# Conditioned RMS-normalised gated feed-forward with ternary down weights and generated adapters

A Trainium2 kernel in raw Bass, and a series of changes to it. Each change is traced through the code, then its result is given.

The kernel treats 32 sequences of 256 rows as 64 tiles of 128 rows, and each engine runs its own program with a loop over 64 steps, the later stages lagging by a few steps. Sync loads the inputs into rotating slots, transposes tiles by DMA and stores results; the tensor engine multiplies in three passes over high and low halves of split operands. Scalar produces most high halves, Gelu and the quantised activations; vector produces most low halves, the gate product, maxima and residuals; gpsimd runs the Newton steps for the reciprocal root after the first sequence, biases and some low halves. Ordering between engines, and between most dependent instructions on one engine, comes from semaphores, with most waits computed from tile and sequence numbers. A tail after each loop handles the last sequences with extra buffers and matmul-based transposes.

## The inputs

The reference program's inputs, by name, type and shape:

~~~text
x: float32 [32, 256, 256]
cond_256: float32 [32, 64]
L0_cond_norm_w: float32 [256, 64]
L0_cond_up_w: float32 [2048, 256]
L0_cond_down_w: float32 [256, 1024]
L1_cond_Wd: float32 [128, 256]
L1_cond_bd: float32 [128]
L1_cond_Wu: float32 [256, 128]
L1_cond_bu: float32 [256]
L1_cond_Wdd: float32 [32768, 64]
L1_cond_bdd: float32 [32768]
L1_cond_Wdu: float32 [32768, 64]
L1_cond_bdu: float32 [32768]
~~~

## The kernel

This version passes the check below. Parts that the changes do not touch are left out, as marked.

~~~python
from contextlib import ExitStack
import concourse.bass as bass
from concourse import mybir
F32 = mybir.dt.float32
F16 = mybir.dt.float16
BF16 = mybir.dt.bfloat16
I32 = mybir.dt.int32
ALU = mybir.AluOpType
ACT = mybir.ActivationFunctionType
AX = mybir.AxisListType
P = 128
B, S, D = 32, 256, 256
C = 64
FF = 1024
BN = 128
TPB = S // P
NT = B * TPB
KD = D // P
JF = FF // P
NC = FF // 512
DELTA_SCALE = 0.1
RMS_EPS = 1e-6
QUANT_EPS = 1e-5
QMAX = 127.0
ROUND = 1.5 * 2.0 ** 23
RSQRT_GUESS = float(0x5F3759DF)
GCH = 16
BCH = 8
CHUNK = GCH * P
NGC = P // GCH
NBK = P // BCH
NGEN = 2 * NGC
GENERATED = 2 * NGEN
POOL_COLS = 1152
POOL_PIECES = 4
U_SCALE = 256.0
W_SCALE = 256.0
C_SCALE = 16.0
A_SCALE = 256.0
XT_SLOTS = 2
XN_SLOTS = 4
QT_SLOTS = 3
AM_SLOTS = 8
# ... lines 44 to 46 left out
AD_SLOTS = 3
OUT_SLOTS = 3
N_SMALL = 6
N_NEWTON = 11
IDLE_FIRST = 8
IDLE_SECOND = 9
LAST_T = NT - 1
LAST_B = B - 1
LAST_ORDER = (1, 0)
HALF = FF // 2
PIECE = HALF // 2
DOWN = 3
def adapter_step(b):
    return max(2 * b + 7, NGEN + 5 + (4 * b + 2) // 3)
ADAPT = [adapter_step(b) for b in range(B)]
def adapter_splits(s):
    return [b for b in range(B) if (min(ADAPT[b] - 2, NT - 4 + b - (B - 4)) if b < LAST_B else NT - 2) == s]
def scales(s):
    return [b for b in range(1, B) if max(2 * b - 2, 1) == s]
def chunk(s, lag):
    return [s - 2 - lag] if 0 <= s - 2 - lag < NGEN else []
def sequences(s, lead):
    return [b for b in range(B) if ADAPT[b] - lead == s]
def outputs(s):
    return sequences(s, -1)
def split_tiles(s):
    return [t for t in range(NT) if max(ADAPT[t // TPB] - 4 + t % TPB, t + DOWN) == s]
def after(engine, semaphore, count):
    if count > 0:
        engine.wait_ge(semaphore, count)
def build(nc, xT, xn, condT, norm_wT, up_wT, down_wT, WdT, bd, WuT, bu, WddT, bddT, WduT, bduT, out):
    with ExitStack() as ctx:
        def sb(name, shape, dt):
            return ctx.enter_context(nc.sbuf_tensor(name, shape, dt))
        def sem(name):
            return ctx.enter_context(nc.semaphore(name))
# ... lines 83 to 133 left out
        bank = [ctx.enter_context(nc.psum_tensor(f"bank{i}", [P, 512], F32)) for i in range(8)]
# ... lines 135 to 194 left out
        x1_done = sem("x1_done")
        x1_hi_done = sem("x1_hi_done")
        x1_lo_done = sem("x1_lo_done")
        x1T_done = [sem(f"x1T_done{i}") for i in range(X1N_SLOTS)]
        ad_hi_done = sem("ad_hi_done")
        ad_done = sem("ad_done")
        mid_full = sem("mid_full")
        relu_done = sem("relu_done")
        last_mid_hi_done = sem("last_mid_hi_done")
        last_mid_done = sem("last_mid_done")
        ident_ready = sem("ident_ready")
        q_turned = sem("q_turned")
        qT_a_done = sem("qT_a_done")
        qT_v_done = sem("qT_v_done")
        low60_done = sem("low60_done")
        x_turned = sem("x_turned")
        x61T_done = sem("x61T_done")
        x62T_done = sem("x62T_done")
        x63T_hi_done = sem("x63T_hi_done")
        x63T_lo_done = sem("x63T_lo_done")
        stored_last = sem("stored_last")
        mid_done = sem("mid_done")
        o_full = sem("o_full")
        outb_done = sem("outb_done")
        out_done = sem("out_done")
        stored = [sem(f"stored{i}") for i in range(OUT_SLOTS)]
        def up_part(part, c, k):
            return part[:, c, k].rearrange("p v f -> p (v f)")
        def slot_count(n, slots):
            return 16 * (n // slots + 1)
# ... lines 225 to 236 left out
        def _(sp):
            def load_x(b):
                after(sp, xs_done, b - XT_SLOTS + 1)
                sp.dma_start(xT_s[:, b % XT_SLOTS], xT[b]).then_inc(ld_xT[b % XT_SLOTS], 16)
                after(sp, x1_done, (b - XN_SLOTS + 1) * TPB)
                sp.dma_start(xn_s[:, b % XN_SLOTS], xn[b]).then_inc(ld_xn[b % XN_SLOTS], 16)
            def load_chunk(q):
                after(sp, w_lo_v, q - 1)
                after(sp, w_lo_p, q - 1)
                src, at = (WddT, q) if q < NGC else (WduT, q - NGC)
                sp.dma_start(stage[:, q % 2, :], src[:, at * CHUNK:(at + 1) * CHUNK]).then_inc(ld_stage[q % 2], 16)
            def transpose_q(t):
                sp.wait_ge(qn_done, t + 1)
                after(sp, y_full, t - QT_SLOTS + 1)
                sp.sem_inc(turn)
                sp.dma_start(qT[:, t % QT_SLOTS], qn[:, t % 2], transpose=True).then_inc(qT_done[t % QT_SLOTS], 16)
            def transpose_x1(t):
                if t < LAST_T - 3:
                    sp.wait_ge(x1_lo_done, t + 1)
                else:
                    sp.wait_ge(x1_hi_done, t + 1)
                    sp.wait_ge(low60_done, 1)
                after(sp, mid_full, t // TPB - X1T_SLOTS + 1)
                sp.sem_inc(turn)
                sp.dma_start(x1T[:, t // TPB % X1T_SLOTS, :, t % TPB], x1n[:, t % X1N_SLOTS].rearrange("p h d -> p (h d)"),
                             transpose=True).then_inc(x1T_done[t % X1N_SLOTS], 16)
            def store(b):
                sp.wait_ge(out_done, b + 1)
                sp.dma_start(out[b], out_s[:, b % OUT_SLOTS]).then_inc(stored[b % OUT_SLOTS], 16)
            def store_last():
                for n, i in enumerate(LAST_ORDER):
# ... lines 268 to 281 left out
            sp.dma_start(bu_row[:], bu.to_broadcast([P, D])).then_inc(ld_small, 16)
            load_chunk(1)
            for s in range(NT):
                for t in split_tiles(s - 1):
                    transpose_x1(t)
                if s >= 1:
                    transpose_q(s - 1)
                for b in sequences(s, -2):
                    store(b)
                if s % TPB == 0 and 2 < s // TPB + 2 < B:
                    load_x(s // TPB + 2)
                for q in chunk(s, -2):
                    if q >= 2:
                        load_chunk(q)
            transpose_x1(LAST_T - 3)
            for b in range(B - 4, LAST_B):
                store(b)
            store_last()
            sp.wait_ge(turn, 2 * NT - 4)
            for i in range(OUT_SLOTS):
                sp.wait_ge(stored[i], 16 * len(range(i, LAST_B, OUT_SLOTS)))
            sp.wait_ge(stored_last, 16 * TPB)
        @block.gpsimd
        def _(pool):
            nc.gpsimd.memset(threehalf[:], 1.5).then_inc(const_ready, 1)
            nc.gpsimd.memset(zero[:], 0.0).then_inc(const_ready, 1)
            nc.gpsimd.memset(cdiag_hi[:], 0.0).then_inc(const_ready, 1)
            nc.gpsimd.memset(cdiag_lo[:], 0.0).then_inc(const_ready, 1)
            nc.gpsimd.memset(ones[:], 1.0).then_inc(const_ready, 1)
            def low_part(q):
                pool.wait_ge(w_hi_p, q + 1)
                piece = POOL_COLS // POOL_PIECES
                for i in range(POOL_PIECES):
                    cols = slice(CHUNK - POOL_COLS + i * piece, CHUNK - POOL_COLS + (i + 1) * piece)
                    ins = nc.gpsimd.tensor_tensor(wsplit[:, q % 2, 1, cols], stage[:, q % 2, cols],
                                                  wsplit[:, q % 2, 0, cols], ALU.subtract)
                ins.then_inc(w_lo_p, 1)
            def rsqrt(b):
                nh, y, tmp = nwt[:, 1], nwt[:, 2], nwt[:, 3]
                pool.wait_ge(guess_done, b * 2 + 2)
                for n in range(3):
                    at = (b - 1) * N_NEWTON + 4 * n
                    if n:
                        pool.wait_ge(newton, at)
                    nc.gpsimd.tensor_tensor(tmp, y, y, ALU.mult).then_inc(newton, 1)
                    pool.wait_ge(newton, at + 1)
                    nc.gpsimd.tensor_tensor(tmp, tmp, nh, ALU.mult).then_inc(newton, 1)
                    pool.wait_ge(newton, at + 2)
                    nc.gpsimd.tensor_tensor(tmp, tmp, threehalf[:], ALU.add).then_inc(newton, 1)
                    pool.wait_ge(newton, at + 3)
                    if n < 2:
                        nc.gpsimd.tensor_tensor(y, y, tmp, ALU.mult).then_inc(newton, 1)
                    else:
                        after(pool, hid_done, (b - XN_SLOTS + 1) * TPB * NC)
                        nc.gpsimd.tensor_tensor(rms[:, b % XN_SLOTS], y, tmp, ALU.mult).then_inc(rms_done, 1)
            def dequantization(t):
                if t == 0:
                    pool.wait_ge(tern_ready, 1)
                pool.wait_ge(amax127_done, t + 1)
                a = amax[:, t % AM_SLOTS]
                nc.gpsimd.tensor_tensor(a[:, 3:4], a[:, 1:2], wsum[:, 1:2], ALU.mult).then_inc(deq_done, 1)
            def adapter_low(b):
                pool.wait_ge(ad_hi_done, b * 2 + 2)
                for w in range(2):
                    src, hi, lo = ad_views(b, w)
                    ins = nc.gpsimd.tensor_tensor(lo, src, hi, ALU.subtract)
                ins.then_inc(ad_done, 1)
            def identity():
                pool.wait_ge(const_ready, 5)
                for out_i in (ident, ident_b):
                    nc.gpsimd.affine_select(out_i[:], ones[:], [[-1, P]], ALU.is_equal, 0.0, base=0, channel_multiplier=1
                                            ).then_inc(ident_ready, 1)
            def residual_low_60():
                pool.wait_ge(x1_hi_done, LAST_T - 2)
                parts = x1n[:, (LAST_T - 3) % X1N_SLOTS]
                nc.gpsimd.tensor_tensor(parts[:, 1], x1[:, (LAST_T - 3) % X1_SLOTS], parts[:, 0], ALU.subtract
                                        ).then_inc(low60_done, 1)
            def output_bias_last():
                for i in LAST_ORDER:
                    pool.wait_ge(x1_done, LAST_T + i)
                    nc.gpsimd.tensor_tensor(late_out[:, i], x1[:, (LAST_T - 1 + i) % X1_SLOTS], bu_row[:], ALU.add
                                            ).then_inc(outb_done, 1)
            def output_bias(b):
                if b == 0:
                    pool.wait_ge(ld_small, 16 * N_SMALL)
                pool.wait_ge(x1_done, b * TPB + TPB)
                after(pool, stored[b % OUT_SLOTS], 16 * (b // OUT_SLOTS))
                for i in range(TPB):
                    nc.gpsimd.tensor_tensor(out_s[:, b % OUT_SLOTS, i], x1[:, (b * TPB + i) % X1_SLOTS], bu_row[:], ALU.add
                                            ).then_inc(outb_done, 1)
            def base_sum():
                pool.wait_ge(ld_small, 16 * N_SMALL)
                nc.gpsimd.tensor_scalar(bias_raw[:], bias_raw[:], DELTA_SCALE, None, ALU.mult).then_inc(base_ready, 1)
                pool.wait_ge(base_ready, 1)
                nc.gpsimd.tensor_tensor(base[:], base[:], bias_raw[:], ALU.add).then_inc(base_ready, 1)
                pool.wait_ge(base_ready, 2)
                nc.gpsimd.tensor_scalar(base[:], base[:], A_SCALE, None, ALU.mult).then_inc(base_ready, 1)
            def middle_low(b):
                pool.wait_ge(relu_done, b * 2 + 2)
                whole, hi, lo = mids(b)
                nc.gpsimd.tensor_tensor(lo, whole, hi, ALU.subtract).then_inc(mid_done, 1)
            for s in range(NT):
                if s == 0:
                    rsqrt(1)
                for b in sequences(s, -1):
                    middle_low(b)
                if s >= 2:
                    dequantization(s - 2)
                for b in sequences(s, 0):
                    output_bias(b)
                if s == 1:
                    base_sum()
                for q in chunk(s, 0):
                    low_part(q)
                for b in scales(s):
                    if b > 1:
                        rsqrt(b)
                for b in adapter_splits(s):
                    adapter_low(b)
                if s == NT - 4:
                    identity()
            dequantization(LAST_T - 1)
            residual_low_60()
            middle_low(B - 4)
            dequantization(LAST_T)
            output_bias(B - 3)
            output_bias(B - 2)
            middle_low(B - 3)
            output_bias_last()
            middle_low(B - 2)
        @block.scalar
        def _(act):
            def high_part(q):
                act.wait_ge(ld_stage[q % 2], slot_count(q, 2))
                after(act, gen_full, 2 * q - 2)
                first, rest = slice(CHUNK - POOL_COLS, CHUNK), slice(0, CHUNK - POOL_COLS)
                nc.scalar.activation(stage[:, q % 2, first], stage[:, q % 2, first], ACT.Copy, scale=W_SCALE
                                     ).then_inc(w_scaled, 1)
                nc.scalar.activation(wsplit[:, q % 2, 0, rest], stage[:, q % 2, rest], ACT.Copy, scale=W_SCALE
                                     ).then_inc(w_hi_v, 1)
                act.wait_ge(w_scaled, q + 1)
                nc.scalar.copy(wsplit[:, q % 2, 0, first], stage[:, q % 2, first]).then_inc(w_hi_p, 1)
            def scaled_high(b):
                act.wait_ge(scale_ready, 1)
                act.wait_ge(ld_xT[b % XT_SLOTS], slot_count(b, XT_SLOTS))
                after(act, u_full, (b - 1) * TPB * NC)
                for k in range(KD):
                    nc.scalar.activation(xs_hi[:, b % 2, k], xT_s[:, b % XT_SLOTS, k], ACT.Copy,
                                         scale=scaleT[:, k, b:b + 1]).then_inc(xs_hi_done, 1)
            def squares(b):
                after(act, sq_done, b * TPB)
                act.wait_ge(ld_xn[b % XN_SLOTS], slot_count(b, XN_SLOTS))
                after(act, ms_done, b - XN_SLOTS + 1)
                for i in range(TPB):
                    nc.scalar.activation(sq_junk[:, i], xn_s[:, b % XN_SLOTS, i], ACT.Square,
                                         accum_out=ssum[:, b % XN_SLOTS, i:i + 1]).then_inc(sq_done, 1)
            def gelu(t, c):
                if c == 0 and t % TPB == 0:
                    act.wait_ge(rms_done, t // TPB + 1)
                after(act, hid_done, (t - 1) * NC + c + 1)
                act.wait_ge(u_full, t * NC + c + 1)
                nc.scalar.activation(gel[:, c], u_gate[c][:], ACT.Gelu,
                                     scale=rms[:, t // TPB % XN_SLOTS, t % TPB:t % TPB + 1]).then_inc(gelu_done, 1)
            def gelu_piece(i):
                after(act, hid_done, LAST_T * NC)
                act.wait_ge(u_full, LAST_T * NC + 2 + i)
                nc.scalar.activation(gel[:, 1, i * PIECE:(i + 1) * PIECE], piece_gate[i][:, 0:PIECE], ACT.Gelu,
                                     scale=rms[:, LAST_B % XN_SLOTS, LAST_T % TPB:LAST_T % TPB + 1]).then_inc(gelu_done, 1)
            def quantize(t):
                act.wait_ge(qscale_done, t + 1)
                part = hid[:, t % 2, 0:HALF] if t == LAST_T else hid[:, t % 2]
                nc.scalar.activation(part, part, ACT.Copy, bias=ROUND,
                                     scale=amax[:, t % AM_SLOTS, 2:3]).then_inc(q_done, 1)
            def quantized(t):
                act.wait_ge(q_done, t + 1)
                if t >= 2:
                    act.wait_ge(qT_done[(t - 2) % QT_SLOTS], slot_count(t - 2, QT_SLOTS))
                cols = slice(0, HALF if t == LAST_T else FF)
                nc.scalar.activation(qn[:, t % 2, cols], hid[:, t % 2, cols], ACT.Copy, bias=-ROUND).then_inc(qn_done, 1)
            def residual_high(t):
                act.wait_ge(x1_done, t + 1)
                if t >= X1N_SLOTS:
                    act.wait_ge(x1T_done[t % X1N_SLOTS], slot_count(t - X1N_SLOTS, X1N_SLOTS))
                nc.scalar.copy(x1n[:, t % X1N_SLOTS, 0], x1[:, t % X1_SLOTS]).then_inc(x1_hi_done, 1)
            def qT_evacuate():
                act.wait_ge(y_full, LAST_T - QT_SLOTS + 1)
                for i in range(2):
                    act.wait_ge(q_turned, 2 * i + 1)
                    nc.scalar.copy(qT[:, LAST_T % QT_SLOTS, 2 * i:2 * i + 2].rearrange("p f q -> p (f q)"),
                                   qT_ps[i][:, 0:2 * P]).then_inc(qT_a_done, 1)
            def x61_evacuate():
                act.wait_ge(mid_full, B - 2 - X1T_SLOTS + 1)
                act.wait_ge(x_turned, 1)
                nc.scalar.copy(x1T[:, (B - 2) % X1T_SLOTS, :, 1], x61_ps[:].rearrange("p (c q) -> p c q", q=P)
                               ).then_inc(x61T_done, 1)
            def x63_hi_evacuate():
                act.wait_ge(mid_full, LAST_B - X1T_SLOTS + 1)
                act.wait_ge(x_turned, 2)
                nc.scalar.copy(x1T[:, LAST_B % X1T_SLOTS, 0:KD, 1],
                               x63_hi_ps[:, 0:KD * P].rearrange("p (c q) -> p c q", q=P)).then_inc(x63T_hi_done, 1)
            def relu_last():
                act.wait_ge(mid_done, B - 2)
                act.wait_ge(o_full, B - 2)
                for n, i in enumerate(LAST_ORDER):
                    cols = slice(i * P, (i + 1) * P)
                    act.wait_ge(mid_full, LAST_B + 1 + n)
                    nc.scalar.activation(late_mid[:, cols], last_mid_ps[i][:, 0:P], ACT.Relu, bias=bd_col[:, 0:1],
                                         scale=1.0 / A_SCALE).then_inc(relu_done, 1)
            def relu(b):
                if b == 0:
                    act.wait_ge(ld_small, 16 * N_SMALL)
                act.wait_ge(mid_full, b + 1)
                if b < B - 3:
                    after(act, mid_done, b)
                    after(act, o_full, b)
                if b == B - 2:
                    act.wait_ge(mid_done, b - 1)
                    act.wait_ge(o_full, b - 1)
                for dst in mids(b)[0:2]:
                    nc.scalar.activation(dst, mid_ps[:, 0:S], ACT.Relu, bias=bd_col[:, 0:1],
                                         scale=1.0 / A_SCALE).then_inc(relu_done, 1)
# ... lines 503 to 505 left out
            nc.scalar.activation(warm[:], zero[:], ACT.Gelu)
            scaled_high(0)
            squares(0)
            for n in range(NC * KD):
                act.wait_ge(ld_up[n], 16)
                nc.scalar.activation(up_part(up_hi, n // KD, n % KD), raw_up[:, n // KD, n % KD], ACT.Copy, scale=U_SCALE
                                     ).then_inc(up_hi_ready, 1)
            for s in range(NT):
                for b in sequences(s, -1):
                    relu(b)
                gelu(s, 0)
                if s == 0:
                    scaled_high(1)
                    squares(1)
                    gelu(0, 1)
                    act.wait_ge(ld_down, 16)
                    nc.scalar.activation(tern[:].rearrange("p j d -> p (j d)"), raw_down, ACT.Abs,
                                         accum_out=wsum[:, 0:1]).then_inc(absum_ready, 1)
                if s >= 1:
                    quantize(s - 1)
                if s < LAST_T:
                    for t in split_tiles(s):
                        residual_high(t)
                if s >= 1:
                    quantized(s - 1)
                if 0 < s < LAST_T:
                    gelu(s, 1)
                for q in chunk(s, 0):
                    high_part(q)
                if s % TPB == 0 and 1 < s // TPB + 1 < B:
                    scaled_high(s // TPB + 1)
                for b in scales(s + 1):
                    if b > 1:
                        squares(b)
            residual_high(LAST_T - 3)
            gelu_piece(0)
            gelu_piece(1)
            relu(B - 4)
            quantize(LAST_T)
            quantized(LAST_T)
            qT_evacuate()
            residual_high(LAST_T - 2)
            residual_high(LAST_T - 1)
            relu(B - 3)
            x61_evacuate()
            x63_hi_evacuate()
            relu(B - 2)
            relu_last()
        @block.vector
        def _(dve):
            dve.wait_ge(scale_full, 1)
            nc.vector.tensor_scalar(scaleT[:], mid_ps[:, 0:KD * B].rearrange("p (k b) -> p k b", k=KD),
                                    1.0, None, ALU.add).then_inc(scale_ready, 1)
# ... lines 559 to 570 left out
            def low_part(q):
                cols = slice(0, CHUNK - POOL_COLS)
                dve.wait_ge(w_hi_v, q + 1)
                nc.vector.scalar_tensor_tensor(out=wsplit[:, q % 2, 1, cols], in0=stage[:, q % 2, cols], scalar=W_SCALE,
                                               in1=wsplit[:, q % 2, 0, cols], op0=ALU.mult, op1=ALU.subtract
                                               ).then_inc(w_lo_v, 1)
            def evacuate(q, n):
                w = q // NGC
                at = (q % NGC * 2 + n) * 2 * BCH
                if q == 0:
                    dve.wait_ge(base_ready, 3)
                dve.wait_ge(gen_full, 2 * q + n + 1)
                nc.vector.scalar_tensor_tensor(
                    out=adapt[:, w, :, at:at + 2 * BCH].rearrange("p b m -> p m b"),
                    in0=gen_ps[(2 * q + n) % 3][:].rearrange("p (m b) -> p m b", b=B),
                    scalar=DELTA_SCALE * A_SCALE / (W_SCALE * C_SCALE),
                    in1=base[:, w, at:at + 2 * BCH].unsqueeze(2).to_broadcast([P, 2 * BCH, B]),
                    op0=ALU.mult, op1=ALU.add).then_inc(gen_done, 1)
            def ternary_first():
                dve.wait_ge(absum_full, 1)
                nc.vector.tensor_scalar(wsum[:, 1:2], sum_ps, 1.0 / (D * FF), QUANT_EPS, ALU.mult, ALU.max
                                        ).then_inc(tern_ready, 1)
                dve.wait_ge(tern_ready, 1)
                nc.vector.reciprocal(wsum[:, 2:3], wsum[:, 1:2]).then_inc(tern_ready, 1)
                dve.wait_ge(tern_ready, 2)
                nc.vector.tensor_scalar(raw_down, raw_down, wsum[:, 2:3], ROUND, ALU.mult, ALU.add
                                        ).then_inc(tern_ready, 1)
# ... lines 598 to 601 left out
            def ternary_third():
                dve.wait_ge(tern_ready, 4)
                nc.vector.tensor_scalar(tern[:].rearrange("p j d -> p (j d)"), raw_down, ROUND, None,
                                        ALU.subtract).then_inc(tern_ready, 1)
            def scaled_low(b):
                dve.wait_ge(xs_hi_done, b * KD + KD)
                for k in range(KD):
                    ins = nc.vector.scalar_tensor_tensor(
                        out=xs_lo[:, b % 2, k], in0=xT_s[:, b % XT_SLOTS, k], scalar=scaleT[:, k, b:b + 1],
                        in1=xs_hi[:, b % 2, k], op0=ALU.mult, op1=ALU.subtract)
                ins.then_inc(xs_done, 1)
            def rsqrt_guess(b):
                dve.wait_ge(sq_done, b * TPB + TPB)
# ... lines 615 to 621 left out
            def gate(t, c):
                dve.wait_ge(gelu_done, t * NC + c + 1)
                if c == 0:
                    after(dve, qn_done, t - 1)
                nc.vector.scalar_tensor_tensor(
                    out=hid[:, t % 2, c * 512:(c + 1) * 512], in0=u_val[c][:],
                    scalar=rms[:, t // TPB % XN_SLOTS, t % TPB:t % TPB + 1], in1=gel[:, c],
                    op0=ALU.mult, op1=ALU.mult).then_inc(hid_done, 1)
# ... lines 630 to 655 left out
            def maximum_first():
                dve.wait_ge(hid_done, LAST_T * NC + 1)
                a = amax[:, LAST_T % AM_SLOTS]
                nc.vector.tensor_reduce(a[:, 0:1], hid[:, LAST_T % 2, 0:HALF], AX.X, ALU.max, apply_absolute_value=True
                                        ).then_inc(amax_done, 1)
                dve.wait_ge(amax_done, LAST_T + 1)
                nc.vector.tensor_scalar(a[:, 0:1], a[:, 0:1], QUANT_EPS, None, ALU.max).then_inc(amax_done, 1)
            def quantize_last():
# ... lines 664 to 674 left out
                nc.vector.tensor_scalar(hid[:, slot, HALF:], hid[:, slot, HALF:], a[:, 2:3], ROUND, ALU.mult, ALU.add
                                        ).then_inc(last_q_done, 1)
                dve.wait_ge(last_q_done, 1)
                dve.wait_ge(qT_done[(LAST_T - 2) % QT_SLOTS], slot_count(LAST_T - 2, QT_SLOTS))
                nc.vector.tensor_scalar(qn[:, slot, HALF:], hid[:, slot, HALF:], ROUND, None, ALU.subtract
                                        ).then_inc(last_qn_done, 1)
            def residual_high_last():
                dve.wait_ge(x1_done, LAST_T + 1)
                dve.wait_ge(x1T_done[LAST_T % X1N_SLOTS], slot_count(LAST_T - X1N_SLOTS, X1N_SLOTS))
                nc.vector.tensor_copy(x1n[:, LAST_T % X1N_SLOTS, 0], x1[:, LAST_T % X1_SLOTS]).then_inc(x1_hi_done, 1)
            def qT_evacuate():
                dve.wait_ge(y_full, LAST_T - QT_SLOTS + 1)
                for i in range(2):
                    dve.wait_ge(q_turned, 2 * i + 2)
                    nc.vector.tensor_copy(qT[:, LAST_T % QT_SLOTS, 4 + 2 * i:6 + 2 * i].rearrange("p f q -> p (f q)"),
                                          qT_ps[2 + i][:, 0:2 * P]).then_inc(qT_v_done, 1)
            def x63_lo_evacuate():
                dve.wait_ge(mid_full, LAST_B - X1T_SLOTS + 1)
                dve.wait_ge(x_turned, 3)
                nc.vector.tensor_copy(x1T[:, LAST_B % X1T_SLOTS, KD:2 * KD, 1],
                                      x63_lo_ps[:, 0:KD * P].rearrange("p (c q) -> p c q", q=P)).then_inc(x63T_lo_done, 1)
            def x62_evacuate():
                dve.wait_ge(x_turned, 4)
# ... lines 698 to 714 left out
            def residual(t):
                dve.wait_ge(y_full, t + 1)
                dve.wait_ge(deq_done, t + 1)
                after(dve, outb_done, t - X1_SLOTS + 1)
                after(dve, x1_lo_done, t - X1_SLOTS + 1)
                nc.vector.scalar_tensor_tensor(
                    out=x1[:, t % X1_SLOTS], in0=(late_y_ps if t == LAST_T - 1 else y_ps)[:, 0:D], scalar=amax[:, t % AM_SLOTS, 3:4],
                    in1=xn_s[:, t // TPB % XN_SLOTS, t % TPB], op0=ALU.mult, op1=ALU.add).then_inc(x1_done, 1)
            def residual_low(t):
                dve.wait_ge(x1_hi_done, NT if t >= LAST_T - 1 else t + 1)
                parts = x1n[:, t % X1N_SLOTS]
                nc.vector.tensor_tensor(parts[:, 1], x1[:, t % X1_SLOTS], parts[:, 0], ALU.subtract
                                        ).then_inc(x1_lo_done, 1)
            def adapter_high(b):
                if b < B - 2:
                    after(dve, o_full, b - AD_SLOTS + 1)
                if b == 0:
                    dve.wait_ge(gen_done, GENERATED)
                for w in range(2):
                    src, hi, _ = ad_views(b, w)
                    nc.vector.tensor_scalar(hi, src, 1.0, None, ALU.mult).then_inc(ad_hi_done, 1)
            def total(b):
                dve.wait_ge(o_full, b + 1)
                dve.wait_ge(outb_done, b * TPB + TPB)
                o = out_s[:, b % OUT_SLOTS].rearrange("p t d -> p (t d)")
                nc.vector.scalar_tensor_tensor(out=o, in0=out_ps[b % 2][:], scalar=1.0 / A_SCALE,
                                               in1=o, op0=ALU.mult, op1=ALU.add).then_inc(out_done, 1)
            def rsqrt_first():
                nh, y, tmp = nwt[:, 1], nwt[:, 2], nwt[:, 3]
                for n in range(3):
# ... lines 745 to 750 left out
                    if n < 2:
                        nc.vector.scalar_tensor_tensor(out=y, in0=tmp, scalar=1.5, in1=y, op0=ALU.add, op1=ALU.mult
                                                       ).then_inc(first_root, 1)
                    else:
                        nc.vector.scalar_tensor_tensor(out=rms[:, 0], in0=tmp, scalar=1.5, in1=y, op0=ALU.add, op1=ALU.mult
                                                       ).then_inc(rms_done, 1)
            scaled_low(0)
            rsqrt_guess(0)
            rsqrt_first()
            for n in range(NC * KD):
                c, k = n // KD, n % KD
                dve.wait_ge(up_hi_ready, n + 1)
                nc.vector.scalar_tensor_tensor(out=up_part(up_lo, c, k), in0=raw_up[:, c, k], scalar=U_SCALE,
                                               in1=up_part(up_hi, c, k), op0=ALU.mult, op1=ALU.subtract
                                               ).then_inc(up_ready, 1)
            for s in range(NT):
                gate(s, 0)
                if s == 0:
                    scaled_low(1)
                    rsqrt_guess(1)
                if s == 2:
                    ternary_second()
                    ternary_third()
                if s >= DOWN:
                    residual(s - DOWN)
                for b in sequences(s, -2):
                    total(b)
                for q in chunk(s, 2):
                    evacuate(q, 0)
                    evacuate(q, 1)
                if s % TPB == 1 and 1 < s // TPB + 1 < B:
                    scaled_low(s // TPB + 1)
                for b in scales(s):
                    if b > 1:
                        rsqrt_guess(b)
                for b in adapter_splits(s):
                    adapter_high(b)
                if s < LAST_T:
                    gate(s, 1)
                    quant_scale(s)
                    if s == 1:
                        ternary_first()
                    for t in split_tiles(s):
                        residual_low(t)
                for q in chunk(s, 0):
                    low_part(q)
            maximum_first()
            gate_piece(0)
            maximum_second()
            gate_piece(1)
            quantize_last()
            residual(LAST_T - 2)
            qT_evacuate()
            residual(LAST_T - 1)
            residual_low(LAST_T - 2)
            residual(LAST_T)
            residual_high_last()
            residual_low(LAST_T)
            residual_low(LAST_T - 1)
            x63_lo_evacuate()
            x62_evacuate()
            total(B - 4)
            total(B - 3)
            split_last()
            total(B - 2)
            total_last()
        @block.tensor
        def _(pe):
            def idle(n):
# ... lines 820 to 824 left out
            for k in range(KD):
                ins = nc.tensor.matmul(mid_ps[:, k * B:(k + 1) * B], normw[:, k * P:(k + 1) * P], cond2[0:C, :],
                                       start=True, stop=True)
            ins.then_inc(scale_full, 1)
            idle(IDLE_SECOND)
            pe.wait_ge(cdiag_ready, 4)
            pe.wait_ge(scale_ready, 1)
            def up(t, c):
                after(pe, gelu_done, (t - 1) * NC + c + 1)
                after(pe, hid_done, (t - 1) * NC + c + 1)
                cols = slice(t % TPB * P, (t % TPB + 1) * P)
                for k in range(KD):
                    passes = ((xs_hi, up_hi), (xs_lo, up_hi), (xs_hi, up_lo))
                    for n, (a, w) in enumerate(passes):
                        if t % TPB == 0 and c == 0 and k == 0 and a is xs_lo:
                            pe.wait_ge(xs_done, t // TPB + 1)
                        if t == 0 and n == 0:
                            pe.wait_ge(up_hi_ready, c * KD + k + 1)
                        if t == 0 and n == 2:
                            pe.wait_ge(up_ready, c * KD + k + 1)
                        for v, dst in enumerate((u_val[c], u_gate[c])):
                            ins = nc.tensor.matmul(dst[:], a[:, t // TPB % 2, k, cols], w[:, c, k, v, :],
                                                   start=(k == 0 and n == 0), stop=(k == KD - 1 and n == 2))
                ins.then_inc(u_full, 1)
            def down(t):
                if t == 0:
                    pe.wait_ge(tern_ready, 5)
                pe.wait_ge(qT_done[t % QT_SLOTS], slot_count(t, QT_SLOTS))
                if t < LAST_T - 1:
                    after(pe, x1_done, t)
                else:
                    pe.wait_ge(out_done, B - 4)
                for f in range(JF):
                    ins = nc.tensor.matmul((late_y_ps if t == LAST_T - 1 else y_ps)[:, 0:D], qT[:, t % QT_SLOTS, f], tern[:, f],
                                           start=(f == 0), stop=(f == JF - 1))
                ins.then_inc(y_full, 1)
            def up_last(i):
                pe.wait_ge(gelu_done, LAST_T * NC + i)
                pe.wait_ge(hid_done, LAST_T * NC + i)
                cols = slice(LAST_T % TPB * P, (LAST_T % TPB + 1) * P)
                for k in range(KD):
                    for n, (a, w) in enumerate(((xs_hi, up_hi), (xs_hi, up_lo), (xs_lo, up_hi))):
                        for v, dst in enumerate((piece_val[i], piece_gate[i])):
                            ins = nc.tensor.matmul(dst[:, 0:PIECE], a[:, LAST_B % 2, k, cols],
                                                   w[:, 1, k, v, i * PIECE:(i + 1) * PIECE],
                                                   start=(k == 0 and n == 0), stop=(k == KD - 1 and n == 2))
                ins.then_inc(u_full, 1)
            def q_transpose():
                pe.wait_ge(ident_ready, 2)
                pe.wait_ge(hid_done, LAST_T * NC + 3)
                pe.wait_ge(qn_done, NT)
                for n, pair in enumerate((0, 2, 1, 3)):
                    if n == 1:
                        pe.wait_ge(last_qn_done, 1)
                    for j in range(2):
                        f = 2 * pair + j
                        ins = nc.tensor.matmul(qT_ps[pair][:, j * P:(j + 1) * P], qn[:, LAST_T % 2, f * P:(f + 1) * P],
                                               ident_b[:], start=True, stop=True)
                    ins.then_inc(q_turned, 1)
            def down_last():
# ... lines 885 to 891 left out
                ins.then_inc(y_full, 1)
            def x_transpose(t, dst, parts):
                for c, part in enumerate(parts):
                    for k in range(KD):
                        at = (c * KD + k) * P
                        ins = nc.tensor.matmul(dst[:, at:at + P], x1n[:, t % X1N_SLOTS, part, k * P:(k + 1) * P], ident[:],
                                               start=True, stop=True)
                ins.then_inc(x_turned, 1)
# ... lines 900 to 912 left out
            def middle(b):
                for i in range(TPB):
# ... lines 915 to 917 left out
                    else:
                        pe.wait_ge(x1T_done[t % X1N_SLOTS], slot_count(t, X1N_SLOTS))
                pe.wait_ge(ad_done, b + 1)
                after(pe, relu_done, b * 2)
# ... lines 922 to 928 left out
                ins.then_inc(mid_full, 1)
            def output(b):
                pe.wait_ge(mid_done, b + 1)
                after(pe, out_done, b - 1)
                if b == B - 3:
                    pe.wait_ge(x1_done, LAST_T)
                (_, m_hi, m_lo), (w_hi, w_lo) = mids(b), ad_parts(b)
                for i in range(TPB):
                    passes = ((m_hi, w_hi), (m_hi, w_lo), (m_lo, w_hi))
                    for n, (a, w) in enumerate(passes):
                        ins = nc.tensor.matmul(out_ps[b % 2][:, i * D:(i + 1) * D], a[:, i * P:(i + 1) * P],
                                               w[:, 1], start=(n == 0), stop=(n == 2))
                ins.then_inc(o_full, 1)
# ... lines 942 to 957 left out
            def output_last():
                w_hi, w_lo = ad_parts(LAST_B)
                for count, i in enumerate(LAST_ORDER):
                    pe.wait_ge(last_mid_done, count + 1)
                    passes = ((late_mid_hi, w_hi), (late_mid_hi, w_lo), (late_mid_lo, w_hi))
                    for n, (a, w) in enumerate(passes):
                        ins = nc.tensor.matmul(last_out_ps[i][:, 0:D], a[:, i * P:(i + 1) * P], w[:, 1],
                                               start=(n == 0), stop=(n == 2))
                    ins.then_inc(o_full, 1)
            for s in range(NT):
                if s % TPB == 0:
                    pe.wait_ge(xs_done, s // TPB + 1)
                up(s, 0)
                if s >= DOWN:
                    down(s - DOWN)
                if s < LAST_T:
                    up(s, 1)
                else:
                    up_last(0)
                    up_last(1)
                if s == 1:
                    pe.wait_ge(absum_ready, 1)
                    nc.tensor.matmul(sum_ps, ones[:], wsum[:, 0:1], start=True, stop=True).then_inc(absum_full, 1)
                for q in chunk(s, 1):
                    generate(q)
                for b in outputs(s):
                    output(b)
                for b in sequences(s, 0):
                    middle(b)
            down(LAST_T - 2)
            middle(B - 3)
            output(B - 4)
            down(LAST_T - 1)
            q_transpose()
            down_last()
            pe.wait_ge(x1_lo_done, LAST_T - 2)
            x_transpose(LAST_T - 2, x61_ps, (0, 1))
            output(B - 3)
            pe.wait_ge(x1_hi_done, NT)
            x_transpose(LAST_T, x63_hi_ps, (0,))
            pe.wait_ge(x1_lo_done, LAST_T - 1)
            x_transpose(LAST_T, x63_lo_ps, (1,))
            pe.wait_ge(x1_lo_done, LAST_T)
            x_transpose(LAST_T - 1, x62_ps, (0, 1))
            middle(B - 2)
            middle_last(1)
            middle_last(0)
            output(B - 2)
            output_last()
def kernel(x, cond_256, L0_cond_norm_w, L0_cond_up_w, L0_cond_down_w, L1_cond_Wd, L1_cond_bd, L1_cond_Wu,
           L1_cond_bu, L1_cond_Wdd, L1_cond_bdd, L1_cond_Wdu, L1_cond_bdu):
    import numpy as np
    import concourse.bacc as bacc
    from concourse.bass_utils import run_bass_kernel_spmd
# ... lines 1012 to 1030 left out
    args = [nc.dram_tensor(f"in_{n}", a.shape, F32, kind="ExternalInput").ap() for n, a in arrays.items()]
    args.append(nc.dram_tensor("out_0", (B, P, TPB, D), F32, kind="ExternalOutput").ap())
# ... lines 1033 to 1036 left out
~~~

## The check

Each version is built for the chip and then run in the instruction-level simulator with its race detector on. The run must end, and the outputs must be finite and agree with the reference within bounds. A version can fail by a data race (a PSUM bank conflict among them), a semaphore race, a deadlock, NaN or inf, wrong values, a read of memory that it has not written, or a refusal by the build. The simulator fills memory that was never written with NaN and refuses most reads of bytes that still belong to an earlier tile.

## Change 1, to the kernel above

~~~diff
--- before.py
+++ after.py
@@ -288,7 +288,7 @@
                     transpose_q(s - 1)
                 for b in sequences(s, -2):
                     store(b)
-                if s % TPB == 0 and 2 < s // TPB + 2 < B:
+                if s % TPB == 0 and s // TPB + 2 < B:
                     load_x(s // TPB + 2)
                 for q in chunk(s, -2):
                     if q >= 2:
@@ -528,15 +528,14 @@
                         residual_high(t)
                 if s >= 1:
                     quantized(s - 1)
-                if 0 < s < LAST_T:
+                if s < LAST_T:
                     gelu(s, 1)
                 for q in chunk(s, 0):
                     high_part(q)
-                if s % TPB == 0 and 1 < s // TPB + 1 < B:
+                if s % TPB == 0 and s // TPB + 1 < B:
                     scaled_high(s // TPB + 1)
                 for b in scales(s + 1):
-                    if b > 1:
-                        squares(b)
+                    squares(b)
             residual_high(LAST_T - 3)
             gelu_piece(0)
             gelu_piece(1)
~~~

The change drops the lower bounds on the sync queue's load_x call and on the scalar loop's gelu(s, 1), scaled_high and squares calls, so these also run at s = 0. Two things are to be checked: whether load_x(2) is issued exactly once over the whole sync program, and whether gelu(0, 1), scaled_high(1) and squares(1) each run exactly once, as counts on gelu_done, xs_hi_done and sq_done assume.

In the kernel the sync loop first calls load_x at s = 2, for b = 3, and reaches b = 4 at s = 4. load_x(4) waits for xs_done at 3, which needs scaled_low(2) and therefore ld_xT[0] at 32, so load_x(2) already stands ahead of the loop. With `s // TPB + 2 < B` it is issued a second time at s = 0.

The lines under `if s == 0:` still call scaled_high(1), squares(1) and gelu(0, 1), and the general calls repeat all three, since scales(1) is [1]. The second gelu(0, 1) writes gel[:, 1] again. Its hid_done count is 0, so `after` skips it, and u_full at 2 was met before the first. Only the ACT.Abs pass lies between, with no wait on gelu_done. The Trainium skill (ScalarE: Activation LUTs) says back-to-back ACTIVATEs overlap, so issue order alone does not order two writes on this engine, and no semaphore wait separates these two writes of gel.

The extra gelu_done also lets gate(1, 0), which waits for 3, pass early. The repeated load is a separate fault; neither gelu waits for it, so scalar reaches its pair regardless.

Verdict: it fails with a data race.

Result: the version failed with a data race.

~~~text
RaceCondition: Single-core race (core 0)
WRITE(gel) without proper synchronization with prior op WRITE(gel) which is Activation instruction #17, but this WRITE is only synchronized with Activation instructions through #11.
Prior Instruction I-2108 : ACT Activation wait:S[u_full]>=2 out=[dt.float32@gel_set+512:[[1024, 128], [1, 512]]] in=[dt.float32@bank3_set:[[512, 128], [1, 512]], 0, dt.float32@rms_set:[[8, 128], [1, 1]], 0] func=ActivationFunctionType.Gelu  update:S[gelu_done]++1
Current Instruction I-2112 : ACT Activation wait:S[u_full]>=2 out=[dt.float32@gel_set+512:[[1024, 128], [1, 512]]] in=[dt.float32@bank3_set:[[512, 128], [1, 512]], 0, dt.float32@rms_set:[[8, 128], [1, 1]], 0] func=ActivationFunctionType.Gelu  update:S[gelu_done]++1
~~~

## Change 2, to the kernel above

~~~diff
--- before.py
+++ after.py
@@ -288,7 +288,7 @@
                     transpose_q(s - 1)
                 for b in sequences(s, -2):
                     store(b)
-                if s % TPB == 0 and 2 < s // TPB + 2 < B:
+                if s % TPB == 0 and s // TPB + 2 < B:
                     load_x(s // TPB + 2)
                 for q in chunk(s, -2):
                     if q >= 2:
~~~

The change drops the lower bound from the condition on the sync queue's load_x call, so that the loop also calls load_x(2) at s = 0. Two things are to be checked: whether ld_xT[0] and ld_xn[2] receive exactly the increments that slot_count assumes for each load, and whether no DMA writes a slot of xT_s or xn_s that scaled_high, scaled_low, squares or residual may still read.

load_x(2) fills slot 0 of xT_s and slot 2 of xn_s. scaled_high(2) waits for ld_xT[0] at 32, and load_x(4) waits for xs_done at 3, which only follows scaled_high(2). The second 16 on ld_xT[0] therefore comes from a load_x(2) ahead of the loop. The call at s = 0 adds 16 more: ld_xT[0] reaches 48, the count scaled_high(4) waits for, and ld_xn[2] reaches 32, the count squares(6) waits for. Both semaphores run one load ahead of their data.

The only wait that the call at s = 0 puts in front of the second transfer is `after(sp, xs_done, b - XT_SLOTS + 1)` with count 1, already met for the first; the x1_done count is -2 and is skipped. Neither ld_xT[0] at 32 nor xs_done at 3 is waited for ahead of it. The second transfer writes xT_s slot 0 while the first may be landing and scaled_high(2) or scaled_low(2) may be reading. The Trainium skill (DMA: Bandwidth & Descriptors) says a later transfer's write may finish before an earlier one's, so the two writes of xT_s are unordered.

Verdict: it fails with a data race.

Result: the version failed with a data race.

~~~text
RaceCondition: Single-core race (core 0)
WRITE(xT_s) without proper synchronization with prior op WRITE(xT_s) that updates ld_xT0 to 32, but this WRITE only waited on ld_xT0 >= 16. Both are SDMA packets (numbered per (queue, engine) ring, over the whole run, in the order their producers registered them): prior is packets on HWDGE queue of SP (qSPDynamicHW) engines 0,1,2,3,4,5,6,7,8,9,10,11,12,13,14,15 (#11 on engine 0); current is packets on HWDGE queue of SP (qSPDynamicHW) engines 0,1,2,3,4,5,6,7,8,9,10,11,12,13,14,15 (#20 on engine 0): same ring (engine 0), but no packet from #11 up to (not including) #20 carries DMB or WB, and a b [cut]
[cut]
~~~

## Change 3, to the kernel above

~~~diff
--- before.py
+++ after.py
@@ -834,13 +834,11 @@
                 after(pe, hid_done, (t - 1) * NC + c + 1)
                 cols = slice(t % TPB * P, (t % TPB + 1) * P)
                 for k in range(KD):
-                    passes = ((xs_hi, up_hi), (xs_lo, up_hi), (xs_hi, up_lo))
+                    passes = ((xs_hi, up_hi), (xs_hi, up_lo), (xs_lo, up_hi))
                     for n, (a, w) in enumerate(passes):
-                        if t % TPB == 0 and c == 0 and k == 0 and a is xs_lo:
-                            pe.wait_ge(xs_done, t // TPB + 1)
                         if t == 0 and n == 0:
                             pe.wait_ge(up_hi_ready, c * KD + k + 1)
-                        if t == 0 and n == 2:
+                        if t == 0 and n == 1:
                             pe.wait_ge(up_ready, c * KD + k + 1)
                         for v, dst in enumerate((u_val[c], u_gate[c])):
                             ins = nc.tensor.matmul(dst[:], a[:, t // TPB % 2, k, cols], w[:, c, k, v, :],
@@ -968,6 +966,9 @@
                 if s % TPB == 0:
                     pe.wait_ge(xs_done, s // TPB + 1)
                 up(s, 0)
+                if s == 1:
+                    pe.wait_ge(absum_ready, 1)
+                    nc.tensor.matmul(sum_ps, ones[:], wsum[:, 0:1], start=True, stop=True).then_inc(absum_full, 1)
                 if s >= DOWN:
                     down(s - DOWN)
                 if s < LAST_T:
@@ -975,9 +976,6 @@
                 else:
                     up_last(0)
                     up_last(1)
-                if s == 1:
-                    pe.wait_ge(absum_ready, 1)
-                    nc.tensor.matmul(sum_ps, ones[:], wsum[:, 0:1], start=True, stop=True).then_inc(absum_full, 1)
                 for q in chunk(s, 1):
                     generate(q)
                 for b in outputs(s):
~~~

The change puts the up_lo pass before the xs_lo pass in up, moves the up_ready wait with it, removes the inner xs_done wait, and issues the sum_ps matmul before up(1, 1). Two things are to be checked: whether every matmul reading xs_lo or up_lo follows a sufficient wait on xs_done or up_ready, and whether absum_ready can arrive, with the bank of sum_ps free, before up(1, 1) is issued.

At even s the tensor loop runs `pe.wait_ge(xs_done, s // TPB + 1)` ahead of up(s, 0), so scaled_low of that sequence is complete before any pass; odd s reads the same sequence. The inner wait repeated this count. up_lo is now read at n = 1, where t == 0 waits for up_ready at counts 1 to 4, one per (c, k) block, and later tiles come behind those waits. `start` stays at n = 0 and `stop` at n = 2. Each operand is read behind its wait.

absum_ready is posted in scalar's s = 0 block, after scaled_high(1), squares(1) and gelu(0, 1), whose only tensor count is u_full at 2, from up(0, 1). Nothing there needs up(1, 1), so the wait returns. `s >= DOWN` is false at s = 1, so the matmul crosses up(1, 1) alone. up fills whole banks of 512 columns through `dst[:]`; the starting kernel wrote sum_ps right behind it with no wait for its readers, so sum_ps lies in another bank. Of the other banks, down and generate first write at s = 3, middle and output later, and mid_ps was read before scale_ready, already awaited, so the bank is free.

Verdict: it passes the check.

Result: the version passed the check.

## Change 4, on top of change 3

~~~diff
--- before.py
+++ after.py
@@ -206,7 +206,8 @@
         q_turned = sem("q_turned")
         qT_a_done = sem("qT_a_done")
         qT_v_done = sem("qT_v_done")
-        low60_done = sem("low60_done")
+        last_x1_hi_done = sem("last_x1_hi_done")
+        late_lo_done = sem("late_lo_done")
         x_turned = sem("x_turned")
         x61T_done = sem("x61T_done")
         x62T_done = sem("x62T_done")
@@ -251,11 +252,10 @@
                 sp.sem_inc(turn)
                 sp.dma_start(qT[:, t % QT_SLOTS], qn[:, t % 2], transpose=True).then_inc(qT_done[t % QT_SLOTS], 16)
             def transpose_x1(t):
-                if t < LAST_T - 3:
+                if t < LAST_T - 4:
                     sp.wait_ge(x1_lo_done, t + 1)
                 else:
-                    sp.wait_ge(x1_hi_done, t + 1)
-                    sp.wait_ge(low60_done, 1)
+                    sp.wait_ge(late_lo_done, t - LAST_T + 5)
                 after(sp, mid_full, t // TPB - X1T_SLOTS + 1)
                 sp.sem_inc(turn)
                 sp.dma_start(x1T[:, t // TPB % X1T_SLOTS, :, t % TPB], x1n[:, t % X1N_SLOTS].rearrange("p h d -> p (h d)"),
@@ -351,11 +351,11 @@
                 for out_i in (ident, ident_b):
                     nc.gpsimd.affine_select(out_i[:], ones[:], [[-1, P]], ALU.is_equal, 0.0, base=0, channel_multiplier=1
                                             ).then_inc(ident_ready, 1)
-            def residual_low_60():
-                pool.wait_ge(x1_hi_done, LAST_T - 2)
-                parts = x1n[:, (LAST_T - 3) % X1N_SLOTS]
-                nc.gpsimd.tensor_tensor(parts[:, 1], x1[:, (LAST_T - 3) % X1_SLOTS], parts[:, 0], ALU.subtract
-                                        ).then_inc(low60_done, 1)
+            def residual_low(t):
+                pool.wait_ge(x1_hi_done, t + 1)
+                parts = x1n[:, t % X1N_SLOTS]
+                nc.gpsimd.tensor_tensor(parts[:, 1], x1[:, t % X1_SLOTS], parts[:, 0], ALU.subtract
+                                        ).then_inc(late_lo_done, 1)
             def output_bias_last():
                 for i in LAST_ORDER:
                     pool.wait_ge(x1_done, LAST_T + i)
@@ -396,19 +396,22 @@
                 for b in scales(s):
                     if b > 1:
                         rsqrt(b)
+                if s == LAST_T - 1:
+                    residual_low(LAST_T - 4)
                 for b in adapter_splits(s):
                     adapter_low(b)
                 if s == NT - 4:
                     identity()
+            output_bias(B - 3)
             dequantization(LAST_T - 1)
-            residual_low_60()
+            residual_low(LAST_T - 3)
             middle_low(B - 4)
             dequantization(LAST_T)
-            output_bias(B - 3)
+            residual_low(LAST_T - 2)
+            middle_low(B - 3)
             output_bias(B - 2)
-            middle_low(B - 3)
+            middle_low(B - 2)
             output_bias_last()
-            middle_low(B - 2)
         @block.scalar
         def _(act):
             def high_part(q):
@@ -526,6 +529,8 @@
                 if s < LAST_T:
                     for t in split_tiles(s):
                         residual_high(t)
+                if s == LAST_T:
+                    gelu_piece(0)
                 if s >= 1:
                     quantized(s - 1)
                 if 0 < s < LAST_T:
@@ -537,16 +542,15 @@
                 for b in scales(s + 1):
                     if b > 1:
                         squares(b)
+            gelu_piece(1)
             residual_high(LAST_T - 3)
-            gelu_piece(0)
-            gelu_piece(1)
             relu(B - 4)
             quantize(LAST_T)
             quantized(LAST_T)
             qT_evacuate()
             residual_high(LAST_T - 2)
+            relu(B - 3)
             residual_high(LAST_T - 1)
-            relu(B - 3)
             x61_evacuate()
             x63_hi_evacuate()
             relu(B - 2)
@@ -681,7 +685,7 @@
             def residual_high_last():
                 dve.wait_ge(x1_done, LAST_T + 1)
                 dve.wait_ge(x1T_done[LAST_T % X1N_SLOTS], slot_count(LAST_T - X1N_SLOTS, X1N_SLOTS))
-                nc.vector.tensor_copy(x1n[:, LAST_T % X1N_SLOTS, 0], x1[:, LAST_T % X1_SLOTS]).then_inc(x1_hi_done, 1)
+                nc.vector.tensor_copy(x1n[:, LAST_T % X1N_SLOTS, 0], x1[:, LAST_T % X1_SLOTS]).then_inc(last_x1_hi_done, 1)
             def qT_evacuate():
                 dve.wait_ge(y_full, LAST_T - QT_SLOTS + 1)
                 for i in range(2):
@@ -721,7 +725,10 @@
                     out=x1[:, t % X1_SLOTS], in0=(late_y_ps if t == LAST_T - 1 else y_ps)[:, 0:D], scalar=amax[:, t % AM_SLOTS, 3:4],
                     in1=xn_s[:, t // TPB % XN_SLOTS, t % TPB], op0=ALU.mult, op1=ALU.add).then_inc(x1_done, 1)
             def residual_low(t):
-                dve.wait_ge(x1_hi_done, NT if t >= LAST_T - 1 else t + 1)
+                if t < LAST_T:
+                    dve.wait_ge(x1_hi_done, t + 1)
+                else:
+                    dve.wait_ge(last_x1_hi_done, 1)
                 parts = x1n[:, t % X1N_SLOTS]
                 nc.vector.tensor_tensor(parts[:, 1], x1[:, t % X1_SLOTS], parts[:, 0], ALU.subtract
                                         ).then_inc(x1_lo_done, 1)
@@ -764,6 +771,8 @@
                                                in1=up_part(up_hi, c, k), op0=ALU.mult, op1=ALU.subtract
                                                ).then_inc(up_ready, 1)
             for s in range(NT):
+                if s == LAST_T:
+                    total(B - 5)
                 gate(s, 0)
                 if s == 0:
                     scaled_low(1)
@@ -773,8 +782,9 @@
                     ternary_third()
                 if s >= DOWN:
                     residual(s - DOWN)
-                for b in sequences(s, -2):
-                    total(b)
+                if s < LAST_T:
+                    for b in sequences(s, -2):
+                        total(b)
                 for q in chunk(s, 2):
                     evacuate(q, 0)
                     evacuate(q, 1)
@@ -791,7 +801,8 @@
                     if s == 1:
                         ternary_first()
                     for t in split_tiles(s):
-                        residual_low(t)
+                        if t < LAST_T - 4:
+                            residual_low(t)
                 for q in chunk(s, 0):
                     low_part(q)
             maximum_first()
@@ -802,7 +813,6 @@
             residual(LAST_T - 2)
             qT_evacuate()
             residual(LAST_T - 1)
-            residual_low(LAST_T - 2)
             residual(LAST_T)
             residual_high_last()
             residual_low(LAST_T)
~~~

The change moves residual_low of tiles LAST_T - 4 and LAST_T - 2 from vector to gpsimd, which already had LAST_T - 3, all three under late_lo_done, signals residual_high_last on last_x1_hi_done, and reorders tail work on three engines. Two things are to be checked: whether gelu_piece(0) can complete before quantized(LAST_T - 1) is issued, and whether the increments left on x1_hi_done and x1_lo_done reach every count waited for and cover the tiles then read.

gelu_piece(0) waits for hid_done at 126 and u_full at 128. up posts 126 for tiles 0 to 62, up(63, 0) the next and up_last(0) the last. Ahead of up_last(0) stands down(60), which needs quantized(60) and x1_done at 60; up_last(0) needs gelu_done and hid_done at 126, both from tile 62. None needs quantized(62), so the piece completes.

x1_lo_done gets 59 increments in vector's loop, then residual_low(LAST_T) and residual_low(LAST_T - 1): 61. These alone meet `pe.wait_ge(x1_lo_done, LAST_T - 2)`. The low half of tile LAST_T - 2 is written by gpsimd under late_lo_done at 3, and no tensor wait names it; sync's waits stop at 2. Vector's residual(LAST_T) waits for deq_done at 64, but dequantization(LAST_T) stands ahead of that subtraction on gpsimd. `x_transpose(LAST_T - 2, x61_ps, (0, 1))` reads x1n unordered.

x1_hi_done also ends at 63 under `pe.wait_ge(x1_hi_done, NT)`, which could never return, but that wait stands behind this transpose on the tensor queue, so the read comes first.

Verdict: it fails with a data race.

Result: the version failed with a data race.

~~~text
RaceCondition: Single-core race (core 0)
READ(x1n) without proper synchronization with prior op WRITE(x1n) which is Pool instruction #671, but this READ is only synchronized with Pool instructions through #670.
Prior Instruction I-2062 :  PL TensorTensor wait:S[x1_hi_done]>=62 out=[dt.float16@x1n_set+768:[[2048, 128], [1, 256]]] in=[dt.float32@x1_set+256:[[5120, 128], [1, 256]], dt.float16@x1n_set+512:[[2048, 128], [1, 256]]] op=AluOpType.subtract  update:S[late_lo_done]++1
Current Instruction I-9240 :  PE Matmult out=[dt.float32@bank0_set+256:[[512, 128], [1, 128]]] in=[dt.float16@ident_set:[[128, 128], [1, 128]], dt.float16@x1n_set+768:[[2048, 128], [1, 128]]] start_tensor_calc=True stop_tensor_calc=True tile_size=(128, 128) tile_position=(0, 0) 
~~~

## Change 5, to the kernel above

~~~diff
--- before.py
+++ after.py
@@ -206,7 +206,7 @@
         q_turned = sem("q_turned")
         qT_a_done = sem("qT_a_done")
         qT_v_done = sem("qT_v_done")
-        low60_done = sem("low60_done")
+        late_lo_done = sem("late_lo_done")
         x_turned = sem("x_turned")
         x61T_done = sem("x61T_done")
         x62T_done = sem("x62T_done")
@@ -251,11 +251,10 @@
                 sp.sem_inc(turn)
                 sp.dma_start(qT[:, t % QT_SLOTS], qn[:, t % 2], transpose=True).then_inc(qT_done[t % QT_SLOTS], 16)
             def transpose_x1(t):
-                if t < LAST_T - 3:
+                if t < LAST_T - 4:
                     sp.wait_ge(x1_lo_done, t + 1)
                 else:
-                    sp.wait_ge(x1_hi_done, t + 1)
-                    sp.wait_ge(low60_done, 1)
+                    sp.wait_ge(late_lo_done, t - LAST_T + 5)
                 after(sp, mid_full, t // TPB - X1T_SLOTS + 1)
                 sp.sem_inc(turn)
                 sp.dma_start(x1T[:, t // TPB % X1T_SLOTS, :, t % TPB], x1n[:, t % X1N_SLOTS].rearrange("p h d -> p (h d)"),
@@ -351,11 +350,11 @@
                 for out_i in (ident, ident_b):
                     nc.gpsimd.affine_select(out_i[:], ones[:], [[-1, P]], ALU.is_equal, 0.0, base=0, channel_multiplier=1
                                             ).then_inc(ident_ready, 1)
-            def residual_low_60():
-                pool.wait_ge(x1_hi_done, LAST_T - 2)
-                parts = x1n[:, (LAST_T - 3) % X1N_SLOTS]
-                nc.gpsimd.tensor_tensor(parts[:, 1], x1[:, (LAST_T - 3) % X1_SLOTS], parts[:, 0], ALU.subtract
-                                        ).then_inc(low60_done, 1)
+            def residual_low(t):
+                pool.wait_ge(x1_hi_done, t + 1)
+                parts = x1n[:, t % X1N_SLOTS]
+                nc.gpsimd.tensor_tensor(parts[:, 1], x1[:, t % X1_SLOTS], parts[:, 0], ALU.subtract
+                                        ).then_inc(late_lo_done, 1)
             def output_bias_last():
                 for i in LAST_ORDER:
                     pool.wait_ge(x1_done, LAST_T + i)
@@ -396,19 +395,22 @@
                 for b in scales(s):
                     if b > 1:
                         rsqrt(b)
+                if s == LAST_T - 1:
+                    residual_low(LAST_T - 4)
                 for b in adapter_splits(s):
                     adapter_low(b)
                 if s == NT - 4:
                     identity()
+            output_bias(B - 3)
             dequantization(LAST_T - 1)
-            residual_low_60()
+            residual_low(LAST_T - 3)
             middle_low(B - 4)
             dequantization(LAST_T)
-            output_bias(B - 3)
+            residual_low(LAST_T - 2)
+            middle_low(B - 3)
             output_bias(B - 2)
-            middle_low(B - 3)
+            middle_low(B - 2)
             output_bias_last()
-            middle_low(B - 2)
         @block.scalar
         def _(act):
             def high_part(q):
@@ -526,6 +528,8 @@
                 if s < LAST_T:
                     for t in split_tiles(s):
                         residual_high(t)
+                if s == LAST_T:
+                    gelu_piece(0)
                 if s >= 1:
                     quantized(s - 1)
                 if 0 < s < LAST_T:
@@ -537,16 +541,15 @@
                 for b in scales(s + 1):
                     if b > 1:
                         squares(b)
+            gelu_piece(1)
             residual_high(LAST_T - 3)
-            gelu_piece(0)
-            gelu_piece(1)
             relu(B - 4)
             quantize(LAST_T)
             quantized(LAST_T)
             qT_evacuate()
             residual_high(LAST_T - 2)
+            relu(B - 3)
             residual_high(LAST_T - 1)
-            relu(B - 3)
             x61_evacuate()
             x63_hi_evacuate()
             relu(B - 2)
@@ -764,6 +767,8 @@
                                                in1=up_part(up_hi, c, k), op0=ALU.mult, op1=ALU.subtract
                                                ).then_inc(up_ready, 1)
             for s in range(NT):
+                if s == LAST_T:
+                    total(B - 5)
                 gate(s, 0)
                 if s == 0:
                     scaled_low(1)
@@ -773,8 +778,9 @@
                     ternary_third()
                 if s >= DOWN:
                     residual(s - DOWN)
-                for b in sequences(s, -2):
-                    total(b)
+                if s < LAST_T:
+                    for b in sequences(s, -2):
+                        total(b)
                 for q in chunk(s, 2):
                     evacuate(q, 0)
                     evacuate(q, 1)
@@ -791,7 +797,8 @@
                     if s == 1:
                         ternary_first()
                     for t in split_tiles(s):
-                        residual_low(t)
+                        if t < LAST_T - 4:
+                            residual_low(t)
                 for q in chunk(s, 0):
                     low_part(q)
             maximum_first()
@@ -802,7 +809,6 @@
             residual(LAST_T - 2)
             qT_evacuate()
             residual(LAST_T - 1)
-            residual_low(LAST_T - 2)
             residual(LAST_T)
             residual_high_last()
             residual_low(LAST_T)
@@ -990,15 +996,15 @@
             down(LAST_T - 1)
             q_transpose()
             down_last()
-            pe.wait_ge(x1_lo_done, LAST_T - 2)
+            pe.wait_ge(late_lo_done, 3)
             x_transpose(LAST_T - 2, x61_ps, (0, 1))
-            output(B - 3)
             pe.wait_ge(x1_hi_done, NT)
             x_transpose(LAST_T, x63_hi_ps, (0,))
-            pe.wait_ge(x1_lo_done, LAST_T - 1)
+            pe.wait_ge(x1_lo_done, LAST_T - 3)
             x_transpose(LAST_T, x63_lo_ps, (1,))
-            pe.wait_ge(x1_lo_done, LAST_T)
+            pe.wait_ge(x1_lo_done, LAST_T - 2)
             x_transpose(LAST_T - 1, x62_ps, (0, 1))
+            output(B - 3)
             middle(B - 2)
             middle_last(1)
             middle_last(0)
~~~

The change moves vector's residual_low for tiles LAST_T - 4 and LAST_T - 2 to gpsimd, which already had LAST_T - 3, all three under late_lo_done, adjusts the tensor engine's waits, and reorders tail work, including output(B - 3). Two things are to be checked: whether x1_hi_done reaching LAST_T - 1 proves that residual_high(LAST_T - 2) has finished before gpsimd reads its tile, and whether the new x1_lo_done counts cover the halves that x_transpose reads.

Scalar's residual_high adds one to x1_hi_done per tile and has added 61 after tile LAST_T - 3. residual_high_last on vector adds one for tile LAST_T. gpsimd's residual_low(LAST_T - 2) waits for LAST_T - 1 = 62. The diff deletes vector's residual_low(LAST_T - 2), whose wait for that same count stood ahead of residual_high_last. The deq_done count of 64 that residual(LAST_T) needs is posted by dequantization(LAST_T), which gpsimd issues ahead of residual_low(LAST_T - 2), so it does not hold vector back behind that wait.

Scalar's 61 plus vector's one can therefore make 62 while residual_high(LAST_T - 2) is still waiting on scalar. The wait can pass on either engine's increment, and gpsimd can subtract a high half that is not written.

x1_lo_done gets 59 increments in vector's loop, the 60th from residual_low(LAST_T) and the 61st from residual_low(LAST_T - 1). The waits for LAST_T - 3 and LAST_T - 2 match these low halves, and late_lo_done at 3 counts all three gpsimd subtractions. The fault is the shared x1_hi_done.

Verdict: it fails with a semaphore race.

Result: the version failed with a semaphore race.

~~~text
SemaphoreRace: DVE (I-5321) increments semaphore 157:x1_hi_done from 63 to 64 and is not ordered after Pool (I-2062)'s wait for it >= 62, which can be met by Activation (I-3563) (incremented it to 62) and also by this update: on hardware the wait may pass after either.
~~~

## Change 6, to the kernel above

~~~diff
--- before.py
+++ after.py
@@ -515,9 +515,6 @@
                     relu(b)
                 gelu(s, 0)
                 if s == 0:
-                    scaled_high(1)
-                    squares(1)
-                    gelu(0, 1)
                     act.wait_ge(ld_down, 16)
                     nc.scalar.activation(tern[:].rearrange("p j d -> p (j d)"), raw_down, ACT.Abs,
                                          accum_out=wsum[:, 0:1]).then_inc(absum_ready, 1)
@@ -528,15 +525,14 @@
                         residual_high(t)
                 if s >= 1:
                     quantized(s - 1)
-                if 0 < s < LAST_T:
+                if s < LAST_T:
                     gelu(s, 1)
                 for q in chunk(s, 0):
                     high_part(q)
-                if s % TPB == 0 and 1 < s // TPB + 1 < B:
+                if s % TPB == 0 and s // TPB + 1 < B:
                     scaled_high(s // TPB + 1)
                 for b in scales(s + 1):
-                    if b > 1:
-                        squares(b)
+                    squares(b)
             residual_high(LAST_T - 3)
             gelu_piece(0)
             gelu_piece(1)
~~~

The change removes the scalar engine's early scaled_high(1), squares(1) and gelu(0, 1) at s = 0 and lets the general calls later in that iteration run them after the ACT.Abs pass. Two things are to be checked: whether each of the three still runs exactly once, and whether gelu(0, 1) can complete while vector waits in scaled_low(1) and rsqrt_guess(1) ahead of gate(0, 1).

At s = 0 `if s < LAST_T:` now calls gelu(0, 1), `s // TPB + 1 < B` gives scaled_high(1), and scales(1) is [1], since max(2 * b - 2, 1) equals 1 for b = 1 only, so squares(1) runs. The dropped bounds excluded nothing at any other step, and the early block no longer makes these calls. gelu_done gets 2, xs_hi_done 4 and sq_done 4 by the end of the iteration: one run each.

After gate(0, 0) vector stops in scaled_low(1) for xs_hi_done at 4, which scalar now posts behind gelu(0, 1). The ACT.Abs pass now ahead of that gelu waits for ld_down alone, and no printed loop issues that load. The gelu skips hid_done, whose count is 0, and waits for u_full at 2. up(0, 1) posts it and has count 0 on gelu_done and hid_done; its up_ready counts 3 and 4 come from vector's loop ahead of `for s in range(NT)`, and xs_done at 1 from scaled_low(0). Nothing there needs gate(0, 1).

scaled_high(1) and squares(1) then wait only for scale_ready, loads of slot 1 and sq_done at 2. Vector passes both stops and reaches gate(0, 1) with gelu_done at 2.

Verdict: it passes the check.

Result: the version passed the check.
